# A change to a kernel

A Trainium2 kernel in raw Bass. Each change is traced through the code before it is run; then its result is given, and at the end why.

## The inputs

From the reference program:

~~~python
kernel_name = 'mk_macaron_d2_jaxref_r8_a08d59'
~~~

The reference program's inputs, by name, type and shape:

~~~text
L0_attn_x: float32 [8, 256, 256]
L0_attn_W_in: float32 [1024, 256]
L0_attn_conv_w: float32 [512, 4]
L0_attn_conv_b: float32 [512]
L0_attn_Wx: float32 [160, 512]
L0_attn_dt_ln_w: float32 [128]
L0_attn_b_ln_w: float32 [16]
L0_attn_c_ln_w: float32 [16]
L0_attn_Wdt: float32 [512, 128]
L0_attn_dt_bias: float32 [512]
L0_attn_A: float32 [512, 16]
L0_attn_D: float32 [512]
L0_attn_Wout: float32 [256, 512]
L0_ffn_gate_w: float32 [16, 256]
L0_ffn_w13: float32 [16, 352, 256]
L0_ffn_w2: float32 [16, 256, 176]
L0_ffn_sw13: float32 [704, 256]
L0_ffn_sw2: float32 [256, 352]
L1_attn_Wq: float32 [256, 256]
L1_attn_bq: float32 [256]
L1_attn_Wk: float32 [256, 256]
L1_attn_bk: float32 [256]
L1_attn_Wv: float32 [256, 256]
L1_attn_bv: float32 [256]
L1_attn_Wo: float32 [256, 256]
L1_attn_bo: float32 [256]
L1_ffn_SU_ug: float32 [256]
L1_ffn_SU_dp: float32 [1024]
L1_ffn_Wscale_ug: float32 [2048]
L1_ffn_Wscale_dp: float32 [256]
L1_ffn_W_up: float32 [1024, 256]
L1_ffn_W_gate: float32 [1024, 256]
L1_ffn_W_down: float32 [256, 1024]
~~~

## The kernel

This version passes the check below. Parts that the changes do not touch are left out, as marked.

~~~python
from contextlib import ExitStack
import numpy as np
import concourse.bass as bass
from concourse import mybir
F32 = mybir.dt.float32
F32R = mybir.dt.float32r
ALU = mybir.AluOpType
ACT = mybir.ActivationFunctionType
AX_X = mybir.AxisListType.X
P = 128
BATCH, SEQ, HID = 8, 256, 256
TOK = BATCH * SEQ
TILES = TOK // P
CHUNK = 512
NCH = TOK // CHUNK
# ... lines 16 to 40 left out
    def at(self, count, it=0):
        v = it * self.per + (count + self.base)
        assert not isinstance(v, int) or v > 0, (self.key, count, it)
        return v
# ... lines 45 to 79 left out
    def at(self, name, shape, dt, off):
        return self.nc.alloc_sbuf_tensor_at(name, list(shape), dt, offset=off)
# ... lines 82 to 85 left out
class Arena:
    def __init__(self, k, tag):
        self.k, self.tag, self.off = k, tag, k.arena
    def new(self, name, shape, dt=F32, over=None):
        off = self.off if over is None else over
        t = self.k.at(self.tag + name, shape, dt, off)
        end = off + -(-4 * int(np.prod(shape[1:])) // 32) * 32
        if over is None:
# ... lines 94 to 96 left out
    at = tile * P
# ... lines 98 to 114 left out
class Tail:
    def __init__(self, k, tag, entry=False, last=False, route=False, back=True):
        self.k, self.entry, self.last, self.route = k, entry, last, route
        k.kind = "tail_"
        self.two = False
# ... lines 120 to 125 left out
        if not entry:
            self.s_back = Sem(k, "back", 2, passes=NCH) if back else None
            self.s_add = Sem(k, "add", 2, credit=1, passes=NCH)
# ... lines 129 to 151 left out
    def final(self, fn, e, lead=None):
        c, self.two = NCH - 1, True
        if fn == self.dve:
            for p in range(2):
                self.add(e, c, p)
                self.stats(e, c, p)
            for p in range(2):
                self.norm(e, c, p)
            self.low(e, c, 0)
            if lead:
                lead(e)
            self.low(e, c, 1)
# ... lines 164 to 170 left out
        self.two = False
    def bank(self, p=1):
        if self.home is not None:
# ... lines 174 to 237 left out
    def logits(self, e, c, bank):
# ... lines 239 to 242 left out
        for kb in range(KB):
            for x in (k.xH, k.xL):
                m = e.matmul(bank[0:2 * NEXP, :], k.gwp[:, kb, :], x[:, kb, bass.ds(c * CHUNK, CHUNK)],
                             start=(kb == 0 and x is k.xH), stop=(kb == KB - 1 and x is k.xL))
# ... lines 247 to 271 left out
    def choose(self, e, c, bank, part=None):
        k, t = self.k, 4 * self.n
        n = [(0, 2, 3 + 2 * t)[part or 0]]
# ... lines 275 to 277 left out
        def step(ins, wait=True):
# ... lines 279 to 282 left out
        if part in (None, 0):
# ... lines 284 to 287 left out
            step(e.tensor_tensor(lg, logits, over, ALU.subtract), wait=(part is None))
        if part == 0:
            return
        if part in (None, 1):
# ... lines 292 to 298 left out
            for j in range(t):
                if j == 0:
                    k.own(e)
                step(e.match_replace(rest[:, j, :], mx[:, j, :], ex[:, j, :], 0.0), wait=(part is None and j == t - 1))
        if part == 1:
# ... lines 304 to 306 left out
        step(e.tensor_reduce(all6, lg, AX_X, ALU.add))
        step(e.tensor_scalar(all6, all6, 1e-20, None, ALU.add))
# ... lines 309 to 329 left out
    def pool(self, e, c, slot):
        if slot in (0, 2) and not self.last:
# ... lines 332 to 334 left out
            e.tensor_scalar(k.rs[:, p, :], k.mv[:, p, :, 1], EPS, None, ALU.add).then_inc(self.s_ve.sem, 1)
# ... lines 336 to 344 left out
    def add(self, e, c, p):
        rows = self.k.X[:, bass.ds(c * 4 + 2 * p, 2), :]
        if self.entry:
            e.wait_ge(self.s_in[c].sem, self.s_in[c].at(16))
        if not self.back:
            return
        e.wait_ge(self.s_back.sem, self.s_back.at(p + 1, c))
        e.tensor_tensor(rows, rows, self.bank(p).rearrange("p (j f) -> p j f", j=2), ALU.add).then_inc(self.s_add.sem, 1)
    def stats(self, e, c, p):
        if self.last:
            return
        k = self.k
        if not self.entry:
            e.wait_ge(self.s_add.sem, self.s_add.at(p + 1, c))
        for j in range(2):
            if j == 0:
                k.own(e)
            e.bn_stats(k.st6[:, p, j, :], k.X[:, c * 4 + 2 * p + j, :]).then_inc(self.s_st.sem, 1)
        for j in range(2):
            e.wait_ge(self.s_st.sem, self.s_st.at(2 * p + j + 1, c))
            k.own(e)
            e.bn_aggr(k.mv[:, p, j, :], k.st6[:, p, j, :]).then_inc(self.s_ag.sem, 1)
# ... lines 367 to 375 left out
    def low(self, e, c, p):
        if self.last:
            return
        k = self.k
        e.wait_ge(self.s_xH.sem, self.s_xH.at(p + 1, c))
        cols = bass.ds(c * CHUNK + p * 256, 256)
        e.tensor_tensor(k.xL[:, :, cols], self.bank(p).rearrange("p (k t) -> p k t", k=KB),
                        k.xH[:, :, cols].bitcast(F32), ALU.subtract).then_inc(self.s_xL.sem, 1)
    def both(self, e, c, p):
# ... lines 385 to 387 left out
        self.low(e, c, p)
    def dve(self, e, c, slot):
        p = slot // 2
        if slot in (0, 2):
            self.add(e, c, p)
            self.stats(e, c, p)
            self.norm(e, c, p)
        if slot in (1, 3):
            self.low(e, c, p)
        if slot == 5:
            self.choose(e, c, self.bank())
class Glu:
# ... lines 400 to 412 left out
    def __init__(self, k, tag, sizes, pack, gates, before, tail, handed=False):
        self.prev = self.next = self.opening = self.beside = None
        self.handed, self.hands, self.guest, self.lends, self.led = handed, False, False, False, False
        tail.spare = True
# ... lines 417 to 419 left out
        self.before, self.tail = before, tail
# ... lines 421 to 501 left out
    def piece(self, e, j):
# ... lines 503 to 506 left out
        at, cols = i % self.PIECES, slice(c * CHUNK, (c + 1) * CHUNK)
# ... lines 508 to 513 left out
        for lo, hi, x in cuts:
            row = ones if x is None else table[x, cols]
# ... lines 516 to 662 left out
    def take(self, e, n):
# ... lines 664 to 669 left out
        for p in range(2):
# ... lines 671 to 675 left out
            m = e.scalar_tensor_tensor(x, self.sums(p), 0.5, x, ALU.mult, ALU.add)
# ... lines 677 to 680 left out
    def vector(self, e):
# ... lines 682 to 685 left out
        for j in range(self.N):
# ... lines 687 to 711 left out
            if tt == 4:
                tail.low(e, tc, 0)
# ... lines 714 to 722 left out
            if tt in (1, 2):
                tail.stats(e, tc, tt - 1)
            if tt == 4:
                tail.low(e, tc, 1)
# ... lines 727 to 735 left out
class Entry:
# ... lines 737 to 743 left out
        self.k, self.x, self.tail, self.prep, self.moe = k, x, tail, prep, moe
# ... lines 745 to 780 left out
        if j + 2 < self.PAIRS:
            t.home = ps[:, 7, :]
            t.act(e, (j + 2) // 2, 2 * (j % 2) + 1)
        t.home = None
        if j in self.GATES:
            t.gates_hi(e, self.GATES[j], self.bank(self.GATES[j]))
        if j in self.LOGITS:
            t.keep_logits(e, self.LOGITS[j], self.bank(self.LOGITS[j]))
        if j - 1 in self.TURN:
            t.exps(e, self.TURN[j - 1])
    def act_late(self, e, j):
        if j in self.BLOCKS:
            self.prep.scalar(e, self.BLOCKS[j])
    def vector(self, e):
        t = self.tail
        for q in range(2):
            t.add(e, 0, q)
            t.stats(e, 0, q)
        for q in range(2):
            t.norm(e, 0, q)
        t.add(e, 1, 0)
        t.stats(e, 1, 0)
        t.low(e, 0, 0)
        self.moe.split_lo(e, 0)
        t.low(e, 0, 1)
        t.add(e, 1, 1)
        t.stats(e, 1, 1)
        t.norm(e, 1, 0)
        self.moe.split_lo(e, 1)
    def dve(self, e, j):
        t = self.tail
        if j + 2 < self.PAIRS:
            t.home = self.k.psum[:, 7, :]
            t.low(e, (j + 2) // 2, j % 2)
            t.home = None
    def dve_late(self, e, j):
        t = self.tail
        if j + 3 < self.PAIRS:
            t.norm(e, (j + 3) // 2, (j + 3) % 2)
        if j + 4 < self.PAIRS:
            t.add(e, (j + 4) // 2, j % 2)
            t.stats(e, (j + 4) // 2, j % 2)
        for part in range(3):
            if j - part in self.TURN:
                c = self.TURN[j - part]
                t.choose(e, c, self.bank(c), part)
        if j in self.BLOCKS:
            self.prep.sums(e, self.BLOCKS[j])
        if j in self.SCALES:
            self.prep.scales(e, self.SCALES[j])
    def pool(self, e):
        for q in range(self.PAIRS):
            self.tail.pool(e, q // 2, 2 * (q % 2))
class Reentry(Entry):
    BLOCKS = SCALES = {}
    def __init__(self, tail, moe):
        self.k, self.tail, self.moe = tail.k, tail, moe
    def pe(self, e, j):
        t = self.tail
        if j == 0:
            e.wait_ge(t.s_add.sem, t.s_add.at(1, NCH - 1))
        elif j + 2 < self.PAIRS:
            e.wait_ge(t.s_xL.sem, t.s_xL.at(j % 2, (j + 2) // 2))
        if self.LOGITS.get(j) == 0:
            e.wait_ge(t.s_add.sem, t.s_add.at(2, NCH - 1))
        super().pe(e, j)
    def act(self, e, j):
        if j == 0:
            for p in range(2):
                self.tail.act(e, 1, 2 * p)
        super().act(e, j)
class Scan:
# ... lines 853 to 866 stand in the diff
    START = {2: ("h0", 1), 3: ("h1", 1), 10: ("g0", 0), 11: ("g1", 0)}
    DIAG = {0: (0,), 1: (1,), 19: (2, 3)}
    def __init__(self, k, tag, ins, before, tail, table):
        self.k, self.ins, self.before, self.tail, self.table = k, ins, before, tail, table
        k.kind = tag
        self.s_load, self.s_wh, self.s_wl = Sem(k, "load"), Sem(k, "wh"), Sem(k, "wl")
        self.s_one, self.s_zero, self.s_diag = Sem(k, "one"), Sem(k, "zero"), Sem(k, "diag")
        self.s_hin, self.s_hp = Sem(k, "hin"), Sem(k, "hp")
        self.s_cv, self.s_u = Sem(k, "cv"), Sem(k, "u")
        self.s_gin, self.s_sg = Sem(k, "gin"), Sem(k, "sg")
        self.s_xp, self.s_sq, self.s_xw = Sem(k, "xp"), Sem(k, "sq"), Sem(k, "xw")
        self.s_ms, self.s_ln, self.s_rt, self.s_nm = Sem(k, "ms"), Sem(k, "ln"), Sem(k, "rt"), Sem(k, "nm")
        self.s_bH, self.s_bc, self.s_kept = Sem(k, "bH"), Sem(k, "bc"), Sem(k, "kept")
        self.s_B = [Sem(k, f"B{i}") for i in range(self.RING)]
        self.s_dt, self.s_abs, self.s_relu, self.s_e = Sem(k, "dt"), Sem(k, "abs"), Sem(k, "relu"), Sem(k, "e")
        self.s_w, self.s_w1, self.s_l = Sem(k, "w"), Sem(k, "w1"), Sem(k, "l")
        self.s_t, self.s_lost = Sem(k, "t"), Sem(k, "lost")
        self.s_delta, self.s_dtu, self.s_Du = Sem(k, "delta"), Sem(k, "dtu"), Sem(k, "Du")
        self.s_dA, self.s_m, self.s_scan = Sem(k, "dA"), Sem(k, "m"), Sem(k, "scan")
        self.s_C, self.s_z, self.s_y, self.s_yg = Sem(k, "C"), Sem(k, "z"), Sem(k, "y"), Sem(k, "yg")
        self.s_o, self.s_tap, self.s_b0 = Sem(k, "o"), Sem(k, "tap"), Sem(k, "b0")
        self.s_tap0 = Sem(k, "tap0")
        tail.by_act, tail.s_pw = 2, Sem(k, "pw", 4, passes=NCH)
        self.prior, last = {}, ("b0", 0)
        for q in range(self.N):
            it = self.job(q)
            if it and it[2] != 1:
                self.prior[it[0:2]], last = last, it[0:2]
        self.prior["out0", NCH - 1], self.prior["out1", NCH - 1] = last, None
        a = Arena(k, tag)
        new = a.new
        W = KB * 2 * IN
        self.sq = [new(f"squares{i}", [n, CHUNK]) for i, n in enumerate(self.NORM)]
        self.wt = [new(f"weighted{i}", [n, CHUNK]) for i, n in enumerate(self.NORM)]
        self.u01 = new("u01", [P, 2, CHUNK])
        self.u23 = [new("u23", [P, 2, CHUNK])]
        self.ln = new("log", [P, 2, CHUNK])
        self.u23.append(new("u23b", [P, 2, CHUNK]))
        self.sg = new("silu_gate", [P, IB, CHUNK])
        self.delta, self.dtu = new("delta", [P, IB, CHUNK]), new("delta_u", [P, IB, CHUNK])
        self.st = [new(f"state{i}", [P, 2, CHUNK]) for i in range(self.NBUF)]
        self.bc = new("BC", [P, 2, CHUNK], F32R)
        assert a.off <= k.arena + Glu.MOE_END
        a.off = k.arena + Glu.MOE_END
        at = a.off
        self.raw = new("w_raw", [P, W])
        self.wL = new("w_lo", [P, W], F32R, over=at)
        self.wH = new("w_hi", [P, W], F32R)
        self.Wx, self.Wdt, self.Wout = new("Wx", [P, IB, XP]), new("Wdt", [P, IN]), new("Wout", [P, IB, HID])
        self.taps, self.Dd = new("taps", [P, IB, KCONV, P]), new("D_diag", [P, IB, P])
        self.hp = new("conv_in", [P, 2, 2, SEQ + KCONV - 1])
        self.Bs = new("B_rows", [P, self.RING, CHUNK])
        self.cw, self.cb = new("conv_w", [P, IB, KCONV]), new("conv_b", [P, IB])
        self.lnw = [new("dt_ln", [P, 1]), new("bc_ln", [2 * NST, 1])]
        self.mean = [new("mean_ts", [P, P]), new("mean_bc", [2 * NST, 2 * NST])]
        self.eps = new("eps", [P, 1])
        self.dtb, self.A, self.D = new("dt_bias", [P, IB]), new("A", [P, IB, NST]), new("D", [P, IB])
        self.eye, self.pick = new("state_pick_raw", [P, 2 * NST]), new("state_pick", [P, 2 * NST], F32R)
        assert a.off <= k.nc.sbuf_usable_end, a.off
        acc = Arena(k, tag)
        acc.off = k.acc_at
        self.yg = acc.new("gated", [P, IB, CHUNK])
        self.ax, self.t = acc.new("exp", [P, 2, CHUNK]), acc.new("lost", [P, 2, CHUNK])
    LOADS = 13
    PACE = 60
    def u(self, c, i):
        return (self.u01 if i < 2 else self.u23[c % 2])[:, i % 2, :]
    def pair(self, c, h):
        return (self.u23[c % 2] if h else self.u01)[:]
    @staticmethod
    def unit(q):
        c, r = divmod(q, 2 * NST)
        return c, r // NST, r % NST
    def job(self, q):
        c, r = divmod(q, self.UNITS)
        name, ahead, *half = self.JOBS.get(r, (None, 0))
        if c == NCH - 1 and r in self.LAST:
            name, ahead, *half = self.LAST[r]
        if c == 0 and r in self.START:
            name, ahead, *half = self.START[r]
        part = half[0] if half else None
        return (name, c + ahead, part) if name and 0 <= c + ahead < NCH else None
    def freed(self, e):
        e.wait_ge(self.s_o.sem, self.s_o.at(4 * NCH))
    def spent(self, e):
        e.wait_ge(self.s_Du.sem, self.s_Du.at(4 * NCH))
        e.wait_ge(self.s_dtu.sem, self.s_dtu.at(2 * NCH))
        e.wait_ge(self.s_yg.sem, self.s_yg.at(2 * NCH - 1))
    def emptied(self, e):
# ... lines 956 to 959 left out
        e.wait_ge(self.s_dtu.sem, self.s_dtu.at(2 * NCH - 1))
# ... lines 961 to 964 left out
                          (self.dtb, "dt_bias"), (self.A, "A"), (self.D, "D"), (self.eye, "state_pick"),
                          (self.mean[1], "mean_bc")):
            e.dma_start(dst[:], i[name]).then_inc(self.s_load.sem, 16)
    def sync(self, e):
        for q in range(self.N):
            c, h, n = self.unit(q)
            if q == self.N - self.UNITS + 12 and self.next:
                self.emptied(e)
                self.next.first(e)
            if q % self.UNITS == 0:
                e.wait_ge(self.s_nm.sem, self.s_nm.at(2 * c + 2))
                e.dma_start(self.table[c], self.wt[1][0:NST, :]).then_inc(self.s_kept.sem, 16)
                e.wait_ge(self.s_kept.sem, self.s_kept.at(16 * (c + 1)))
            if q > self.RING:
                e.wait_ge(self.s_m.sem, self.s_m.at(q - self.RING + 1))
            if q:
                e.dma_start(self.Bs[:, q % self.RING, :], self.table[c, n].partition_broadcast(P)
                            ).then_inc(self.s_B[q % self.RING].sem, 16)
        if self.tail.last:
            self.tail.sync(e)
    def early(self, e):
        e.wait_ge(self.s_load.sem, 16 * self.LOADS)
        w, step = self.raw.shape[1] // 4, self.PACE
        for n in range(4):
            if n % 2 == 0:
                e.wait_ge(self.prev.s_hL.sem, self.prev.s_hL.at(step + 1))
                step += 1
            e.tensor_copy(self.wH[:, n * w:(n + 1) * w], self.raw[:, n * w:(n + 1) * w]).then_inc(self.s_wh.sem, 1)
        e.wait_ge(self.s_wh.sem, self.s_wh.at(4))
        for n in range(4):
            if n % 2 == 0:
                e.wait_ge(self.prev.s_hL.sem, self.prev.s_hL.at(step + 1))
                step += 1
            e.tensor_tensor(self.wL[:, n * w:(n + 1) * w], self.raw[:, n * w:(n + 1) * w],
                            self.wH[:, n * w:(n + 1) * w].bitcast(F32), ALU.subtract).then_inc(self.s_wl.sem, 1)
        e.memset(self.mean[0][:], 1.0 / RANK).then_inc(self.s_one.sem, 1)
        e.memset(self.eps[:], EPS).then_inc(self.s_one.sem, 1)
        e.memset(self.hp[:, :, :, 0:KCONV - 1], 0.0).then_inc(self.s_one.sem, 1)
        for m in range(IB):
            e.wait_ge(self.prev.s_hL.sem, self.prev.s_hL.at(step + 1))
            step += 1
            for tap in range(KCONV):
                e.tensor_scalar(self.taps[:, m, tap, :], self.k.ident[:], self.cw[:, m, tap:tap + 1], None,
                                ALU.mult).then_inc(self.s_diag.sem, 1)
        for m in range(IB):
            e.tensor_scalar(self.Dd[:, m, :], self.k.ident[:], self.D[:, m:m + 1], None,
                            ALU.mult).then_inc(self.s_diag.sem, 1)
    def pool(self, e):
        def inputs(q):
            c, h, n = self.unit(q)
            if n == 0:
                e.wait_ge(self.s_dtu.sem, self.s_dtu.at(2 * c + h + 1))
            if q == 1:
                e.wait_ge(self.s_m.sem, self.s_m.at(1))
            e.wait_ge(self.s_B[q % self.RING].sem, self.s_B[q % self.RING].at(16 * ((q - 1) // self.RING + 1)))
            if q >= self.NBUF:
                e.wait_ge(self.s_y.sem, self.s_y.at(q - self.NBUF + 1))
            e.tensor_tensor(self.st[q % self.NBUF][:], self.dtu[:, 2 * h:2 * h + 2, :],
                            self.Bs[:, q % self.RING, :].unsqueeze(1).broadcast_to([P, 2, CHUNK]),
                            ALU.mult).then_inc(self.s_m.sem, 1)
        for slot in (0, 2):
            self.before.pool(e, NCH - 1, slot)
        for q in range(1, 3):
            inputs(q)
        for q in range(self.N):
            c, r = divmod(q, self.UNITS)
            if r == 20 and c + 1 < NCH:
                self.normed(e, c + 1, 0)
            if r == 26 and c + 1 < NCH:
                self.normed(e, c + 1, 1)
            if q + 3 < self.N:
                inputs(q + 3)
            if r in (6, 8, 9, 11):
# ... lines 1038 to 1045 stand in the diff
                self.next.split_lo(e, q + 5 - self.N)
            if c == NCH - 1 and r in (7, 14):
                self.tail.pool(e, 0, 2 * (r == 14))
        if not self.next:
            for slot in (0, 2):
                self.tail.pool(e, NCH - 1, slot)
    def normed(self, e, c, i):
        e.wait_ge(self.s_rt.sem, self.s_rt.at(2 * c + i + 1))
        e.wait_ge(self.s_xw.sem, self.s_xw.at(2 * c + i + 1))
        e.tensor_tensor(self.wt[i][:], self.wt[i][:], self.sq[i][:], ALU.mult).then_inc(self.s_nm.sem, 1)
    def lose(self, e, c, h):
        b = 2 * c + h
        e.wait_ge(self.s_w1.sem, self.s_w1.at(b))
        e.tensor_tensor(self.t[:], self.ax[:], self.t[:], ALU.subtract).then_inc(self.s_t.sem, 1)
    def lost(self, e, c, h):
        b, m = 2 * c + h, slice(2 * h, 2 * h + 2)
        e.wait_ge(self.s_t.sem, self.s_t.at(b + 1))
        e.wait_ge(self.s_relu.sem, self.s_relu.at(4 * c + 2 * h + 2))
        e.tensor_tensor(self.delta[:, m, :], self.delta[:, m, :], self.t[:], ALU.add).then_inc(self.s_lost.sem, 1)
    def step(self, e, c, h):
        b, m = 2 * c + h, slice(2 * h, 2 * h + 2)
        e.wait_ge(self.s_l.sem, self.s_l.at(b + 1))
        e.wait_ge(self.s_lost.sem, self.s_lost.at(b + 1))
        e.tensor_tensor(self.delta[:, m, :], self.delta[:, m, :], self.ln[:], ALU.add).then_inc(self.s_delta.sem, 1)
    def times_u(self, e, c, h):
        b, m = 2 * c + h, slice(2 * h, 2 * h + 2)
        e.wait_ge(self.s_delta.sem, self.s_delta.at(b + 1))
        e.wait_ge(self.s_u.sem, self.s_u.at(4 * c + 2 * h + 2))
        if c:
            e.wait_ge(self.s_m.sem, self.s_m.at(self.UNITS * (c - 1) + NST * (h + 1)))
        e.tensor_tensor(self.dtu[:, m, :], self.delta[:, m, :], self.pair(c, h), ALU.mult).then_inc(self.s_dtu.sem, 1)
    def rows_lo(self, e, c):
        e.wait_ge(self.s_bH.sem, self.s_bH.at(c + 1))
        e.tensor_tensor(self.bc[32:32 + 2 * NST, c % 2, :], self.wt[1][:], self.bc[0:2 * NST, c % 2, :].bitcast(F32),
                        ALU.subtract).then_inc(self.s_bc.sem, 1)
    def first_steps(self, e):
        m = slice(0, 2)
        e.wait_ge(self.s_e.sem, self.s_e.at(1))
        e.tensor_tensor(self.delta[:, m, :], self.delta[:, m, :], self.ax[:], ALU.add).then_inc(self.s_t.sem, 1)
        e.wait_ge(self.s_t.sem, self.s_t.at(1))
        e.wait_ge(self.s_w.sem, self.s_w.at(1))
        e.scalar_tensor_tensor(self.delta[:, m, :], self.t[:], 1.0, self.delta[:, m, :], ALU.subtract,
                               ALU.subtract).then_inc(self.s_lost.sem, 1)
        e.wait_ge(self.s_lost.sem, self.s_lost.at(1))
        e.wait_ge(self.s_l.sem, self.s_l.at(1))
        e.tensor_tensor(self.delta[:, m, :], self.ln[:], self.delta[:, m, :], ALU.subtract).then_inc(self.s_delta.sem, 1)
        self.times_u(e, 0, 0)
    def vacant(self, e, prior):
        if prior is None:
            return
        name, c = prior
        i = int(name[-1]) if name[-1].isdigit() else 0
        if name == "b0":
            e.wait_ge(self.s_m.sem, self.s_m.at(1))
        elif name[0] == "h":
            e.wait_ge(self.s_hp.sem, self.s_hp.at(4 * c + i + 1))
        elif name[0] == "v":
            e.wait_ge(self.s_u.sem, self.s_u.at(4 * c + i + 1))
        elif name[0] == "g":
            e.wait_ge(self.s_sg.sem, self.s_sg.at(4 * c + i + 1))
        elif name[0:2] == "xp":
            e.wait_ge(self.s_xw.sem, self.s_xw.at(2 * c + i + 1))
        elif name[0:2] == "ms":
            e.wait_ge(self.s_ln.sem, self.s_ln.at(2 * c + i + 1))
        elif name[0:2] == "dt":
            e.wait_ge(self.s_relu.sem, self.s_relu.at(4 * c + i + 1))
        elif name[0:3] == "out":
            e.wait_ge(self.tail.s_add.sem, self.tail.s_add.at(i + 1, c))
        elif name[0:2] == "ln":
            e.wait_ge(self.tail.s_xL.sem, self.tail.s_xL.at(i + 1, c))
    def tensor(self, e):
        k, ps = self.k, self.k.psum
        def project(c, m, bank):
            cols = slice(c * CHUNK, (c + 1) * CHUNK)
            self.before.ready(e, c)
            for kb in range(KB):
                w = slice(kb * 2 * IN + m * P, kb * 2 * IN + (m + 1) * P)
                x = three(e, ps[:, bank, :], self.wH[:, w], self.wL[:, w], k.xH[:, kb, cols], k.xL[:, kb, cols],
                          kb == 0, kb == KB - 1)
            return x
        def conv(c, m, bank, part):
            e.wait_ge(self.s_hp.sem, self.s_hp.at(4 * c + m + 1))
            for tap in range(2 * part, 2 * part + 2):
                x = e.matmul(ps[:, bank, :].rearrange("p (s t) -> p s t", s=2), self.taps[:, m, tap, :],
                             self.hp[:, m % 2, :, tap:tap + SEQ], start=(tap == 0), stop=(tap == KCONV - 1))
            if part:
                x.then_inc(self.s_cv.sem, 1)
        def x_proj(c, i, bank, part):
            a, n = ((0, RANK), (RANK, 2 * NST))[i]
            for ib in range(2 * part, 2 * part + 2):
                e.wait_ge(self.s_u.sem, self.s_u.at(4 * c + ib + 1))
                x = e.matmul(ps[0:n, bank, :], self.Wx[:, ib, a:a + n], self.u(c, ib),
                             start=(ib == 0), stop=(ib == IB - 1))
            if part:
                x.then_inc(self.s_xp.sem, 1)
        def mean(c, i, bank):
            n = self.NORM[i]
            e.wait_ge(self.s_sq.sem, self.s_sq.at(2 * c + i + 1))
            e.matmul(ps[0:n, bank, :], self.mean[i][:], self.sq[i][:], start=True, stop=True).then_inc(self.s_ms.sem, 1)
        def times(c, m, bank):
# ... lines 1146 to 1154 stand in the diff
                                 start=(j == 0 and ib == 0), stop=(j == 1 and ib == IB - 1))
                x.then_inc(self.s_o.sem, 1)
        def job(it, bank):
            name, c, part = it
            if part != 1:
                self.vacant(e, self.prior[name, c])
            i = int(name[-1])
            if name[0] == "h":
                project(c, i, bank).then_inc(self.s_hin.sem, 1)
            elif name[0] == "g":
                project(c, IB + i, bank).then_inc(self.s_gin.sem, 1)
            elif name[0] == "v":
                conv(c, i, bank, part)
            elif name[0:2] == "xp":
                x_proj(c, i, bank, part)
            elif name[0:2] == "ms":
                mean(c, i, bank)
# ... lines 1172 to 1178 stand in the diff
                self.tail.home = None
        def begin():
            e.wait_ge(self.s_wl.sem, self.s_wl.at(4))
            for i in range(IB):
                project(0, i, i).then_inc(self.s_hin.sem, 1)
            e.wait_ge(self.s_one.sem, self.s_one.at(3))
            e.wait_ge(self.s_diag.sem, self.s_diag.at(IB * (KCONV + 1)))
            e.wait_ge(self.before.s_add.sem, self.before.s_add.at(2, NCH - 1))
            for ib in range(IB):
                e.wait_ge(self.s_u.sem, self.s_u.at(ib + 1))
                for i, (a, n) in enumerate(((0, RANK), (RANK, 2 * NST))):
                    x = e.matmul(ps[0:n, 5 + i, :], self.Wx[:, ib, a:a + n], self.u(0, ib), start=(ib == 0),
                                 stop=(ib == IB - 1))
                    if ib == IB - 1:
                        x.then_inc(self.s_xp.sem, 1)
            mean(0, 0, 2)
            mean(0, 1, 3)
            for slot in (1, 3):
                self.before.pe(e, NCH - 1, slot)
            times(0, 0, 5)
            e.wait_ge(self.s_xw.sem, self.s_xw.at(2))
            times(0, 1, 6)
            e.wait_ge(self.s_bc.sem, self.s_bc.at(1))
            e.wait_ge(self.before.s_xL.sem, self.before.s_xL.at(2, NCH - 1))
            e.matmul(ps[:, self.BANK, :], self.pick[:, 0:1].broadcast_to([P, P]), self.bc[:, 0, :], start=True,
                     stop=True).then_inc(self.s_b0.sem, 1)
            e.wait_ge(self.s_relu.sem, self.s_relu.at(2))
        def spread(q):
            c, h, n = self.unit(q)
            if q and q % self.UNITS == 0:
                e.wait_ge(self.s_bc.sem, self.s_bc.at(c + 1))
            x = NST + n
            e.matmul(ps[:, 6, :], self.pick[:, x:x + 1].broadcast_to([P, P]), self.bc[:, c % 2, :], start=True,
                     stop=True).then_inc(self.s_C.sem, 1)
        begin()
        spread(0)
        for q in range(self.N):
            c, h, n = self.unit(q)
            if n == 0 and q:
                e.wait_ge(self.s_z.sem, self.s_z.at(q + 1))
                spread(q + 1)
                e.wait_ge(self.s_yg.sem, self.s_yg.at(2 * c + h))
            if n or not q:
                e.wait_ge(self.s_z.sem, self.s_z.at(q + 1))
                if q + 1 < self.N:
                    spread(q + 1)
            for m in range(2):
                x = e.matmul(ps[:, 4 + m, :], k.ident[:], self.st[q % self.NBUF][:, m, :], start=(n == 0), stop=(n == NST - 1))
            x.then_inc(self.s_y.sem, 1)
            if self.job(q):
                job(self.job(q), self.BANK)
            for m in self.DIAG.get(q % self.UNITS, ()):
                e.matmul(ps[:, 4 + m % 2, :], self.Dd[:, m, :], self.u(c, m), start=False,
                         stop=False).then_inc(self.s_Du.sem, 1)
        if self.next:
            self.next.lead_pe(e)
        for i, bank in enumerate(self.ENDS):
            job((f"out{i}", NCH - 1, None), bank)
        if not self.next:
            self.tail.final(self.tail.pe, e)
    def scalar(self, e):
        k, ps = self.k, self.k.psum
        def squares(c, i, bank):
            e.wait_ge(self.s_xp.sem, self.s_xp.at(2 * c + i + 1))
            e.activation(self.sq[i][:], ps[0:self.NORM[i], bank, :], ACT.Square).then_inc(self.s_sq.sem, 1)
        def first_tap(i):
            e.wait_ge(self.s_hp.sem, self.s_hp.at(i + 1))
            e.activation(self.u(0, i).rearrange("p (s t) -> p s t", s=2), self.hp[:, i % 2, :, 0:SEQ], ACT.Copy,
                         scale=self.cw[:, i, 0:1]).then_inc(self.s_tap0.sem, 1)
        def weighted(c, i, bank):
            e.activation(self.wt[i][:], ps[0:self.NORM[i], bank, :], ACT.Copy,
                         scale=self.lnw[i][:]).then_inc(self.s_xw.sem, 1)
        def take(it, bank):
# ... lines 1252 to 1262 left out
            elif name[0] == "v":
                e.wait_ge(self.s_cv.sem, self.s_cv.at(n + 1))
                past = c - 1 - i // 2
                if past >= 0:
                    e.wait_ge(self.s_Du.sem, self.s_Du.at(4 * past + 1 + i))
                    e.wait_ge(self.s_dtu.sem, self.s_dtu.at(2 * past + 1 + i // 2))
# ... lines 1269 to 1342 left out
        for it, bank in ((("h0", 0), 0), (("h1", 0), 1), (("v0", 0), None), (("h2", 0), 2), (("v1", 0), None),
                         (("h3", 0), 3), (("v2", 0), None), (("v3", 0), None)):
# ... lines 1345 to 1366 left out
            if r == 23 and c + 1 < NCH:
                log(c + 1, 0)
            if c == NCH - 1 and r in (9, 16):
                self.tail.act(e, 0, 2 * (r == 16))
            if r == 27 and c + 1 < NCH:
                rows_hi(c + 1)
            if q == self.N - 8 and self.next:
                self.next.lead_act(e)
        if not self.next:
            self.tail.final(self.tail.act, e)
    def vector(self, e):
        k, ps = self.k, self.k.psum
        def convolve(i):
            e.wait_ge(self.s_hp.sem, self.s_hp.at(i + 1))
            u = self.u(0, i).rearrange("p (s t) -> p s t", s=2)
            e.wait_ge(self.s_tap0.sem, self.s_tap0.at(i + 1))
            for tap in range(1, KCONV):
                x, w = self.hp[:, i % 2, :, tap:tap + SEQ], self.cw[:, i, tap:tap + 1]
                if tap > 1:
                    e.wait_ge(self.s_tap.sem, self.s_tap.at(2 * i + tap - 1))
                e.scalar_tensor_tensor(u, x, w, u, ALU.mult, ALU.add).then_inc(
                    (self.s_cv if tap == KCONV - 1 else self.s_tap).sem, 1)
        def scan(q):
            st, b = self.st[q % self.NBUF][:].rearrange("p m t -> p (m t)"), 2 * (q % 2)
            e.wait_ge(self.s_dA.sem, self.s_dA.at(q + 1))
            e.wait_ge(self.s_m.sem, self.s_m.at(q + 1))
            e.tensor_tensor_scan(st, ps[:, b:b + 2, :].rearrange("p b t -> p (b t)"), st, 0.0, ALU.mult,
                                 ALU.add).then_inc(self.s_scan.sem, 1)
        def weigh(q):
            st = self.st[q % self.NBUF]
            e.wait_ge(self.s_scan.sem, self.s_scan.at(q + 1))
            e.wait_ge(self.s_C.sem, self.s_C.at(q + 1))
            e.tensor_tensor(st[:], st[:], ps[:, 6, :].unsqueeze(1).broadcast_to([P, 2, CHUNK]), ALU.mult).then_inc(self.s_z.sem, 1)
        def gate(c, h):
            b, m = 2 * c + h, slice(2 * h, 2 * h + 2)
            e.wait_ge(self.s_y.sem, self.s_y.at(NST * (b + 1)))
            e.wait_ge(self.s_sg.sem, self.s_sg.at(4 * c + 2 * h + 2))
            if c:
                e.wait_ge(self.s_o.sem, self.s_o.at(4 * c))
            e.tensor_tensor(self.yg[:, m, :], ps[:, 4:6, :], self.sg[:, m, :], ALU.mult).then_inc(self.s_yg.sem, 1)
        def add(c, p, bank=self.BANK):
            e.wait_ge(self.s_o.sem, self.s_o.at(4 * c + 2 * p + 2))
            x = k.X[:, 4 * c + 2 * p:4 * c + 2 * p + 2, :].rearrange("p j f -> p (j f)")
            e.tensor_tensor(x, x, ps[:, bank, :], ALU.add).then_inc(self.tail.s_add.sem, 1)
        def low(c, p):
            self.tail.home = ps[:, self.BANK, :]
            self.tail.low(e, c, p)
            self.tail.home = None
        tail = self.before
        self.prev.freed(e)
        e.wait_ge(self.s_load.sem, 16 * self.LOADS)
        e.tensor_copy(self.pick[:], self.eye[:])
        for b in range(2):
            e.tensor_copy(self.bc[64:P, b, :], self.eye[64:P, 0:1].broadcast_to([64, CHUNK]))
        for i in range(IB):
            convolve(i)
        for p in range(2):
            tail.stats(e, NCH - 1, p)
        for p in range(2):
            tail.norm(e, NCH - 1, p)
        self.normed(e, 0, 0)
        tail.both(e, NCH - 1, 0)
        self.normed(e, 0, 1)
        e.memset(ps[:, 0:4, :].rearrange("p b (s t) -> p (b s) t", s=2)[:, :, 0], 0.0).then_inc(self.s_zero.sem, 1)
        e.wait_ge(self.s_nm.sem, self.s_nm.at(2))
        e.tensor_copy(self.bc[0:2 * NST, 0, :], self.wt[1][:]).then_inc(self.s_bH.sem, 1)
        self.rows_lo(e, 0)
        tail.both(e, NCH - 1, 1)
        self.first_steps(e)
        e.wait_ge(self.s_b0.sem, self.s_b0.at(1))
        e.wait_ge(self.s_dtu.sem, self.s_dtu.at(1))
        e.tensor_tensor(self.st[0][:], self.dtu[:, 0:2, :], ps[:, self.BANK, :].unsqueeze(1).broadcast_to([P, 2, CHUNK]),
                        ALU.mult).then_inc(self.s_m.sem, 1)
# ... lines 1440 to 1454 stand in the diff
        for p in range(2):
            add(NCH - 1, p, self.ENDS[p])
        if not self.next:
            self.tail.final(self.tail.dve, e)
class Attention:
    UNITS = 8
    N = NCH * UNITS
    ROWS = 3 * HD + 2
    PAIRS = HEADS // 2
    JOBS = {(0, 1): ("v1", 0), (1, 1): ("q0", 1), (2, 0): ("ln0", -1), (2, 1): ("k0", 1), (3, 1): ("out1", -1),
            (4, 1): ("q1", 1), (5, 1): ("k1", 1), (6, 0): ("ln1", -1), (6, 1): ("v0", 1), (7, 1): ("out0", 0)}
    BANK = 7
    def __init__(self, k, tag, ins, before, tail, rows, fixed):
        self.k, self.ins, self.before, self.tail = k, ins, before, tail
        self.rows, self.fixed = rows, fixed
        k.kind = tag
        self.s_load, self.s_wh, self.s_wl = Sem(k, "load"), Sem(k, "wh"), Sem(k, "wl")
        self.s_fix, self.s_kept, self.s_fill = Sem(k, "fix"), Sem(k, "kept"), Sem(k, "fill")
        self.s_one, self.s_bo = Sem(k, "one"), Sem(k, "bo")
        self.s_in, self.s_hi, self.s_lo = Sem(k, "in"), Sem(k, "hi"), Sem(k, "lo")
        self.s_row = [Sem(k, f"row{i}") for i in range(2)]
        self.s_stack = [[Sem(k, f"stack{i}_{kb}") for kb in range(KB)] for i in range(2)]
        self.s_SA, self.s_S, self.s_nA, self.s_nB = Sem(k, "SA"), Sem(k, "S"), Sem(k, "nA"), Sem(k, "nB")
        self.s_eA, self.s_exp, self.s_rec = Sem(k, "eA"), Sem(k, "exp"), Sem(k, "rec")
        self.s_p, self.s_T = Sem(k, "p"), Sem(k, "T")
        self.s_pt01, self.s_pt2, self.s_pv = Sem(k, "pt01"), Sem(k, "pt2"), Sem(k, "pv")
        self.s_vp, self.s_v = Sem(k, "vp"), Sem(k, "v")
        self.s_oH, self.s_oL, self.s_out = Sem(k, "oH"), Sem(k, "oL"), Sem(k, "out")
        self.prior, last = {}, ("v1", 0)
        for c in range(NCH):
            for u in range(self.UNITS):
                for slot in range(2):
                    job = self.job(c, u, slot)
                    if job:
                        self.prior[job], last = last, job
        self.prior["out1", NCH - 1] = last
        a = Arena(k, tag)
        new = a.new
        self.pt = new("pT", [P, 2, 3, CHUNK])
        self.p0, self.p1 = new("p0", [P, 3, 4, P]), new("p1", [P, 3, 4, SEQ])
        self.v = new("v", [P, 4, self.PAIRS, 3 * HD])
        assert a.off <= k.arena + Glu.FFN_LOW
        a.off = k.arena + Glu.FFN_LOW
        self.st = [new(f"stack{i}", [P, KB, 4, CHUNK], F32R) for i in range(2)]
        W = KB * HID
        self.wH, self.wL = new("w_hi", [P, 4 * W], F32R), new("w_lo", [P, 4 * W], F32R)
        assert a.off <= Glu.early_at(k)
        a.off = Glu.ffn_raw_at(k)
        self.raw, self.mraw = new("w_raw", [P, 4 * W]), new("mask_raw", [P, P])
        assert a.off <= k.nc.sbuf_usable_end
        own = Arena(k, tag)
        own.off = k.gate_at
        new = own.new
        self.mask, self.one = new("mask", [P, P], F32R), new("ident_r", [P, P], F32R)
        self.bo = new("bo", [P, HID])
        self.bq, self.bk, self.bv = new("bq", [P, KB]), new("bk", [P, KB]), new("bv", [P, KB])
        self.bqs = new("bq_scaled", [P, KB])
        self.nm = new("neg_max", [P, 3, 8])
        self.sum, self.rec = new("p_sum", [P, 3, 8]), new("recip", [P, 3, 8])
        assert own.off <= k.gate_at + 4 * TOK
        acc = Arena(k, tag)
        acc.off = k.acc_at
        self.fix = [acc.new(n, [64, CHUNK], t) for n, t in (("fix", F32), ("fix_hi", F32R), ("fix_lo", F32R))]
        acc.off = k.acc_at
        self.oH, self.oL = acc.new("o_hi", [P, KB, CHUNK], F32R), acc.new("o_lo", [P, KB, CHUNK], F32R)
        self.stH, self.stL = acc.new("rows_hi", [P, 2, CHUNK], F32R), acc.new("rows_lo", [P, 2, CHUNK], F32R)
    LOADS = 10
    def job(self, c, u, slot):
        name, ahead = self.JOBS.get((u, slot), (None, 0))
        if not name or name == "v1" and c == 0 or name == "out1" and c == 0 or c + ahead >= NCH:
            return None
        return name, c + ahead
# ... lines 1527 to 1531 left out
        at = (which * KB + kb) * HID
# ... lines 1533 to 1539 left out
    def guest(self, part, e, c, slot):
        tail, c = self.norm_of(c)
        tail.home = self.k.psum[:, self.BANK, :]
        {"pe": tail.pe, "act": tail.act, "low": tail.low}[part](e, c, slot)
        tail.home = None
# ... lines 1545 to 1551 left out
    def sync(self, e):
# ... lines 1553 to 1570 left out
        for c in range(NCH):
            for kb in range(KB):
                n = KB * c + kb
                for i in range(2):
                    e.wait_ge(self.s_lo.sem, self.s_lo.at(2 * n + i + 1))
                    for part, tile in enumerate((self.stH, self.stL)):
                        e.dma_start(self.rows[part, i, c, kb * P:(kb + 1) * P, :],
                                    tile[:, i, :].bitcast(F32)).then_inc(self.s_row[i].sem, 16)
                for i in range(2):
# ... lines 1580 to 1582 left out
                    for part, r in zip(((0, 1, 0), (0, 0, 1))[i], (0, HD, 2 * HD)):
                        src = self.rows[part, i, c, kb * P:(kb + 1) * P, :].rearrange("(m h d) t -> h d m t", h=2, d=HD)
# ... lines 1585 to 1589 left out
    def pool(self, e):
        def bias(c):
            e.wait_ge(self.before.s_xs.sem, self.before.s_xs.at(2, c))
            x = self.k.X[:, 4 * c:4 * c + 4, :]
            e.tensor_tensor(x, x, self.bo[:].unsqueeze(1).broadcast_to([P, 4, HID]), ALU.add).then_inc(self.s_bo.sem, 1)
# ... lines 1595 to 1615 left out
    def vacant(self, e, job):
# ... lines 1617 to 1620 left out
        elif name in ("v0", "v1"):
            e.wait_ge(self.s_v.sem, self.s_v.at(2 * c + n + 1))
        elif name in ("out0", "out1"):
# ... lines 1624 to 1646 left out
    def tensor(self, e):
# ... lines 1648 to 1656 left out
        def output(c, p):
            e.wait_ge(self.s_oL.sem, self.s_oL.at(4 * c + p + 3))
            for j in range(2):
                cols = slice((2 * p + j) * P, (2 * p + j + 1) * P)
                for b in range(KB):
                    m = three(e, ps[:, self.BANK, j * HID:(j + 1) * HID], self.oH[:, b, cols], self.oL[:, b, cols],
                              *self.weight(3, b), j == 0 and b == 0, j == 1 and b == KB - 1)
            m.then_inc(self.s_out.sem, 1)
        def job(c, u, slot):
# ... lines 1666 to 1675 left out
            elif name[0:3] == "out":
                output(c, n)
# ... lines 1678 to 1762 left out
        self.vacant(e, ("out1", c))
        output(c, 1)
# ... lines 1765 to 1804 left out
    def rows_lo(self, e, name, c, bank):
# ... lines 1806 to 1808 left out
        e.scalar_tensor_tensor(self.stL[:, i, :], self.k.psum[:, bank, :], bias[:, kb:kb + 1],
                               self.stH[:, i, :].bitcast(F32), ALU.add, ALU.subtract).then_inc(self.s_lo.sem, 1)
    def scalar(self, e):
# ... lines 1812 to 1839 left out
        def exps(n, part):
            if part == 0:
# ... lines 1842 to 1888 left out
    def vector(self, e):
        k, ps = self.k, self.k.psum
        def out_lo(m):
# ... lines 1892 to 1894 left out
            e.scalar_tensor_tensor(self.oL[:, kb, at], ps[:, 6, 0:SEQ], self.bv[:, kb:kb + 1],
                                   self.oH[:, kb, at].bitcast(F32), ALU.add, ALU.subtract).then_inc(self.s_oL.sem, 1)
        def add(c, p):
            e.wait_ge(self.s_out.sem, self.s_out.at(2 * c + p + 1))
            e.wait_ge(self.s_bo.sem, self.s_bo.at(c + 1))
            x = k.X[:, 4 * c + 2 * p:4 * c + 2 * p + 2, :].rearrange("p j f -> p (j f)")
            e.tensor_tensor(x, x, ps[:, self.BANK, :], ALU.add).then_inc(self.tail.s_add.sem, 1)
        def job(c, u, slot):
# ... lines 1903 to 1909 left out
            elif name[0:3] == "out":
                add(c, n)
            elif name[0:2] == "ln":
                self.guest("low", e, c, n)
# ... lines 1914 to 1931 left out
        def norm(c, u):
            tail, tc = self.norm_of(c - 1)
            if u in (0, 4):
                tail.stats(e, tc, u // 4)
# ... lines 1936 to 1965 left out
        add(NCH - 1, 1)
class Prep:
# ... lines 1968 to 2037 left out
    def sums(self, e, n):
# ... lines 2039 to 2048 left out
        for kb, op in enumerate((ALU.add, ALU.subtract)):
# ... lines 2050 to 2057 left out
    def pool(self, e):
        step = self.PACE
        e.wait_ge(self.s_ev.sem, self.s_ev.at(self.NB + 2))
        for stage, h in enumerate((1, 2, 4)):
# ... lines 2062 to 2066 left out
            for to, op in enumerate((ALU.add, ALU.subtract)):
# ... lines 2068 to 2242 left out
~~~

## The check

Each version is built for the chip and then run in the instruction-level simulator with its race detector on. The run must end, and the outputs must be finite and agree with the reference within bounds. A version can fail by a data race, a semaphore race, a deadlock, NaN or inf, wrong values, a read of memory that it has not written, or a refusal by the build. The simulator fills memory that was never written with NaN and refuses most reads of bytes that still belong to an earlier tile.

## Change 1, to the kernel above

~~~diff
--- before.py
+++ after.py
@@ -853,14 +853,14 @@
     UNITS = 2 * NST
     N = NCH * UNITS
     NBUF = 4
-    LAST = {12: ("ln0", 1 - NCH), 18: ("ln1", 1 - NCH)}
+    LAST = {13: ("ln0", 1 - NCH), 19: ("ln1", 1 - NCH)}
     RING = 4
     BOTH = "natural_log_exp_and_others"
     BANK = 7
     ENDS = (7, 4)
     NORM = (RANK, 2 * NST)
-    JOBS = {0: ("dt2", 0), 1: ("dt3", 0), 2: ("out0", -1), 4: ("v0", 1, 0), 5: ("v0", 1, 1), 6: ("v1", 1, 0),
-            7: ("v1", 1, 1), 8: ("h2", 1), 9: ("h3", 1), 10: ("out1", -1), 12: ("v2", 1, 0), 13: ("v2", 1, 1),
+    JOBS = {0: ("dt2", 0), 1: ("dt3", 0), 2: ("out0", -1, 0), 3: ("out0", -1, 1), 4: ("v0", 1, 0), 5: ("v0", 1, 1), 6: ("v1", 1, 0),
+            7: ("v1", 1, 1), 8: ("h2", 1), 9: ("h3", 1), 10: ("out1", -1, 0), 11: ("out1", -1, 1), 12: ("v2", 1, 0), 13: ("v2", 1, 1),
             14: ("v3", 1, 0), 15: ("v3", 1, 1), 16: ("xp0", 1, 0), 17: ("xp0", 1, 1), 18: ("ms0", 1),
             20: ("dt0", 1), 21: ("dt1", 1), 22: ("xp1", 1, 0), 23: ("xp1", 1, 1), 24: ("ms1", 1),
             25: ("g2", 0), 26: ("g3", 0), 27: ("g0", 1), 29: ("h0", 2), 30: ("h1", 2), 31: ("g1", 1)}
@@ -1038,8 +1038,8 @@
                 (self.lose, self.lost, self.step, self.times_u)[(6, 8, 9, 11).index(r)](e, c, 1)
             if r in (24, 25, 26, 28) and c + 1 < NCH:
                 (self.lose, self.lost, self.step, self.times_u)[(24, 25, 26, 28).index(r)](e, c + 1, 0)
-            if r == 28 and c + 1 < NCH:
-                e.wait_ge(self.s_dtu.sem, self.s_dtu.at(2 * c + 3))
+            if r == 29 and c + 1 < NCH:
+                e.wait_ge(self.s_m.sem, self.s_m.at(q + 4))
                 self.rows_lo(e, c + 1)
                 e.wait_ge(self.s_bc.sem, self.s_bc.at(c + 2))
             if self.next and q in (self.N - 5, self.N - 4):
@@ -1146,9 +1146,9 @@
             e.wait_ge(self.s_nm.sem, self.s_nm.at(2 * c + 1))
             e.matmul(ps[:, bank, :], self.Wdt[:, m * P:(m + 1) * P], self.wt[0][:], start=True,
                      stop=True).then_inc(self.s_dt.sem, 1)
-        def output(c, p, bank):
+        def output(c, p, bank, part):
             e.wait_ge(self.s_yg.sem, self.s_yg.at(2 * c + 2))
-            for j in range(2):
+            for j in range(2) if part is None else (part,):
                 rows = slice((2 * p + j) * P, (2 * p + j + 1) * P)
                 for ib in range(IB):
                     x = e.matmul(ps[:, bank, j * HID:(j + 1) * HID], self.yg[:, ib, rows], self.Wout[:, ib, :],
@@ -1172,7 +1172,7 @@
             elif name[0:2] == "dt":
                 times(c, i, bank)
             elif name[0:3] == "out":
-                output(c, i, bank)
+                output(c, i, bank, part)
             else:
                 self.tail.home = ps[:, bank, :]
                 self.tail.pe(e, c, 2 * i + 1)
@@ -1440,15 +1440,15 @@
         for q in range(self.N):
             c, r = divmod(q, self.UNITS)
             scan(q)
-            if c and r in (4, 12):
-                add(c - 1, 0 if r == 4 else 1)
-            if c == NCH - 1 and r in (14, 20):
-                low(0, r // 20)
+            if c and r in (5, 13):
+                add(c - 1, 0 if r == 5 else 1)
+            if c == NCH - 1 and r in (15, 21):
+                low(0, r // 21)
             weigh(q)
             if q and r % NST == 0:
                 gate((q - 1) // self.UNITS, 0 if r else 1)
-            if c == NCH - 1 and r in (5, 12):
-                self.tail.stats(e, 0, int(r == 12))
+            if c == NCH - 1 and r in (5, 13):
+                self.tail.stats(e, 0, int(r == 13))
         gate(NCH - 1, 1)
         for p in range(2):
             self.tail.stats(e, 1, p)
~~~

### Trace

1. The hunks in order.
 a. `LAST` moves ln0 from r=12 to 13 and ln1 from 18 to 19 (PSUM bank 7, last chunk).
 b. `JOBS` splits out0 into parts at r=2 and 3, and out1 into parts at r=10 and 11 (bank 7, `s_o`).
 c. Pool's `rows_lo` moves from r=28 to r=29. Its preceding wait changes from `s_dtu.at(2c+3)` to `s_m.at(q+4)` (`bc`, `wt[1]`, `s_bc`).
 d. `output` takes `part` and loops over j = 0, 1 or both.
 e. The call passes `part`.
 f. On Vector, `add` moves from r=4, 12 to 5, 13, `low` from 14, 20 to 15, 21, and the second `stats` from 12 to 13.

2. Job table. `DIAG` reaches 19 and the pairs reach r=31, so UNITS=32, NST=16, N=128. Does a new entry hide another one? At c=0, START overrides r=2, 3 (h0, h1 of chunk 1) and r=10, 11 (g0, g1 of chunk 0). The out parts there would have chunk -1 and be None anyway. At c=3, LAST 13 covers v2 part 1, which has chunk 4 and does not exist; 19 is an empty slot. Both parts of each out therefore exist for c=1..3, and no job is lost.

3. `prior`. The loop skips `it[2] == 1`, so part 0 records the predecessor and part 1 reads no entry, because `if part != 1: self.vacant(...)`. The chains are dt3 → out0 → v0, h3 → out1 → v2, and in chunk 3 out1(2) → ln0 → ln1 → g2. The end jobs carry `None` and have their own entries. Every lookup has a key.

4. Split matmul group. Part 0 issues j=0 with `start=(j == 0 and ib == 0)`; part 1 issues j=1 with no start, and stop on its last ib. Does anything clear bank 7's bits between r=2 and r=3? PE issues spread into bank 6 and state sums into banks 4 and 5 there, and DIAG covers only r=0, 1, 19. By the Trainium skill's PSUM page, a start clears bits over its own bank only, so j=1's columns still have clear bits, overwrite on ib=0 and accumulate afterwards. Columns 0:256 are untouched. The result is the same as in one go.

5. `s_o` counts. `x.then_inc(self.s_o.sem, 1)` sits in the j loop, one per j. For c=1, out0 of chunk 0 gives 1 at q=34 and 2 at q=35; out1 gives 3 at q=42 and 4 at q=43. `add(0, 0)` waits for 2 and `add(0, 1)` for 4. The read of bank 7 thus follows the whole group, with no bank conflict. `gate(1, 0)` at q=48 waits `s_o.at(4)` before it rewrites `yg`, so the later part 1 is also covered. The final chunk with `part is None` reaches 16, which is what `freed` waits for.

6. Deadlock by the delayed add? PE at q=36 runs z(37), spread(37), the sums of unit 36, then v0 part 0, whose `vacant` needs `tail.s_add.at(1, 0)`. Vector gives it after scan(37) and before weigh(37). Scan(37) needs m(37), which Pool issues in iteration 34 after y of unit 33, and dA(37) from Scalar. Scalar's loop order is left out. However, v0 is complete only after part 1 at PE q=37, which already needed weigh(37) and so dA(37). A Scalar take of v0 placed before dA(37) would have hung the passing version too, because that dependency is unchanged. So the new wait adds no new cycle through it. weigh(37)'s C value was issued at PE q=36 before the job.

7. The same for out1: v2 part 0 at PE q=44 waits for the add after scan(45). m(45) comes from Pool iteration 42, behind lose, lost and step at 38, 40, 41, which rest on dt2/dt3, earlier PE jobs. times_u at 43 is issued after it. v2 part 1 at q=45 already needed scan(45). No loop.

8. Last chunk, base 96. ln0 at PE q=109 waits for `s_add.at(2, 2)`: Vector's add after scan(109), and PE has already passed z(110), which is weigh(109). Vector's low(0,0) sits between scan(111) and weigh(111) and waits `s_xH`, which Scalar writes after PE's transposes at 109. PE at 109 does not need unit 111. The distance from job to low stays 2, and Scalar's take rides on the job table. Could `tail.act(e, 0, 2)` at Scalar r=16 intervene? It rests on Pool's slot 2 at iteration 110, whose input is stats(0,1), now after weigh(109). That lies before low on Vector. Pool's inputs(113) first needs y count 110, the sums of unit 109, which PE issues before the ln0 job. The chain closes.

9. ln1 at PE q=115 waits `s_xL.at(1, 0)`, from Vector r=15. Vector's units 116 and 117 need spread(116), issued before that job; scan(117) needs m(117) from Pool 114, which needs y count 114. low(0,1) at r=21 then waits xH. `low(0, r // 21)` gives 0 for 15 and 1 for 21. g2 at r=25 waits `s_xL.at(2, 0)`, satisfied from r=21. Bank 7 passes hands in order.

10. stats: `int(r == 13)` gives p=0 at 5 and p=1 at 13, so `s_st` still runs 1..4. Pool's slots at 7 and 14 stay later in the flow. X rows of chunk 0 were added two chunks earlier.

11. `rows_lo` on Pool. At c=0, r=29, q=29: `inputs(32)` has just been issued, and unit k raises `s_m` to k+1, so 33 = q+4. The wait is for Pool's own last instruction and can be met. At c=2, q=93, the value is 97, likewise. Is the old dtu wait still needed? inputs(32) has n=0 and waits `s_dtu.at(3)`, exactly 2c+3. The GPSIMD page says cores are not ordered between consecutive instructions, so an instruction crossing partitions needs a completion wait; here the newest predecessor is awaited, and `s_bc` is awaited afterwards. `wt[1]` from normed at r=26 is complete because sync's table DMA for chunk c+1 waits `s_nm`, B for unit 32 follows that DMA, and inputs(32) waits `s_B[0]`.

12. Can the later `rows_lo` starve PE? spread(32) at PE q=31 waits `s_bc.at(2)`, before the sums of unit 31. Pool at 29 needs y count 29, units 0..28, plus B for unit 32: sync waits `s_nm.at(4)` and m(28), count 29. It also needs `s_bH` from Scalar r=27, which the old place needed earlier. None of these needs spread(32) or y of unit 31. Pool's inputs(33) comes after `s_bc`, and nothing before it needs unit 33.

13. `bc[:, (c+1) % 2]` was last read by spreads of chunk c-1, long before, with y waits on Pool between. `wt[1]` is next rewritten for chunk c+2. That write's own waits are left out; every m after iteration 29 follows `s_bc`. The `emptied` lines are also partly left out; the changed jobs add no reader to the buffers named there.

14. Weighing. All counts, flags and handovers of bank 7 close. The riskiest new access is `rows_lo` after unit 32's product, closed by `self.s_m.at(q + 4)` and by sync not depending on spread. What remains is Scalar's unseen loop order. The forecast is a pass.

Verdict before the run: it passes the check (chance of passing: 90 in 100).

### Result

The version passed the check. It also gave the right result on a Trainium2 chip.

## Why change 1 passed

A near version failed with a data race:

~~~text
RaceCondition: Serialization hazard (Pool instruction with Q7 core 2 writing SBUF partitions 32-47 then Pool instruction with Q7 core 0 writing SBUF partitions 32-47): the earlier instruction is Pool instruction #135 and engine Pool is only synchronized with Pool instructions through #134 when the current instruction issues; two Q7 cores both reading, or both writing, the same 16 SBUF partitions at the same time can corrupt data and hang the Pool engine (seen on trn2 hardware). Make the Pool engine wait for the earlier instruction's completion before it issues the current one.
Earlier instruction:
[cut]
~~~

From that version to this one:

~~~diff
--- before.py
+++ after.py
@@ -1040,5 +1040,5 @@
                 (self.lose, self.lost, self.step, self.times_u)[(24, 25, 26, 28).index(r)](e, c + 1, 0)
             if r == 29 and c + 1 < NCH:
-                e.wait_ge(self.s_dtu.sem, self.s_dtu.at(2 * c + 3))
+                e.wait_ge(self.s_m.sem, self.s_m.at(q + 4))
                 self.rows_lo(e, c + 1)
                 e.wait_ge(self.s_bc.sem, self.s_bc.at(c + 2))
~~~

The place most easily broken is the moved `rows_lo`. Its output `bc[32:32 + 2 * NST, ...]` starts at partition 32, so its Q7 core 0 writes partitions 32-47. A full-height Pool product gives those partitions to core 2. Pool must therefore see the preceding instruction complete before it issues `rows_lo`.

At r=28 the predecessor was `times_u(c + 1, 0)`, and `s_dtu.at(2 * c + 3)` waited for exactly it; that protected the passing kernel. At r=29, `inputs(q + 3)` comes between and writes `st` over all 128 partitions. It raises `s_m` to q+4: 33 at q=29, 97 at q=93. `self.s_m.at(q + 4)` waits for it.

The near version kept the `s_dtu` wait at r=29. Its message says Pool was synchronized through #134 and that core 2 of #135 and core 0 of the next instruction both write 32-47. This fits #134 as likely `times_u` and #135 as likely the product. Afterwards `s_bc.at(c + 2)` holds the next Pool instruction.

The deciding rule, that two cores must not both write (or both read) the same 16 partitions at once, comes from the message. The GPSIMD page supplies only that consecutive Pool instructions are no barrier between cores.

The trace in hindsight. The forecast was right. Step 11 decided it: it identified `inputs(32)` as Pool's newest predecessor, counted 33 and 97, and found that the new wait covers it. Its page argument concerns partitions written by another core; it did not work out that the output starting at 32 gives core 0 the partitions of the product's core 2. 

Steps 6 and 8 rested partly on Scalar's left-out order, and step 13 left the waits before the next `wt[1]` write and part of `emptied` open. The pass settles these for the simulator, and the chip run gave the right result. Step 4's flag reasoning for the split group also agrees with the chip result.

To carry over. When a Pool instruction whose operand starts at another partition is moved behind a different Pool instruction, recheck that its wait names the completion count of its new immediate predecessor, since consecutive Pool instructions do not order the Q7 cores.
